# A change to a kernel

A Trainium2 kernel in Tile for eight cores. Each change is traced through the code before it is run; then its result is given, and at the end why.

## The inputs

From the reference program:

~~~python
kernel_name = 'mk_sandwich_d1_jaxref_r4_604cac'
~~~

The reference program's inputs, by name, type and shape, before any split over the cores:

~~~text
L0_attn_x: bfloat16 [8, 512, 256]
L0_attn_log_A_real: bfloat16 [256, 64]
L0_attn_A_imag: bfloat16 [256, 64]
L0_attn_C_re: bfloat16 [256, 64]
L0_attn_C_im: bfloat16 [256, 64]
L0_attn_log_dt: bfloat16 [256]
L0_attn_D: bfloat16 [256]
L0_attn_ln_w: bfloat16 [256]
L0_attn_ln_b: bfloat16 [256]
L0_ffn_ln_g: bfloat16 [256]
L0_ffn_ln_b: bfloat16 [256]
L0_ffn_rW: bfloat16 [256, 8]
L0_ffn_rb: bfloat16 [8]
L0_ffn_W1: bfloat16 [8, 256, 512]
L0_ffn_b1: bfloat16 [8, 512]
L0_ffn_W2: bfloat16 [8, 512, 256]
L0_ffn_b2: bfloat16 [8, 256]
~~~

## The kernel

This version passes the check below.

~~~python
import contextlib
import numpy as np
import ml_dtypes
from concourse import bass, mybir
F32 = mybir.dt.float32
BF16 = mybir.dt.bfloat16
ALU = mybir.AluOpType
ACT = mybir.ActivationFunctionType
GROUPS = [list(range(8))]
CORES = ("core_a", "core_b", "hbm")
EPS = 1e-5
TWO_PI = 2.0 * np.pi
MAGIC = float(1.5 * 2**23)
def input_shard_spec():
    h = (CORES, None)
    return {
        "L0_attn_x": (CORES, None, None),
        "L0_attn_log_A_real": h,
        "L0_attn_A_imag": h,
        "L0_attn_C_re": h,
        "L0_attn_C_im": h,
        "L0_attn_log_dt": (CORES,),
        "L0_attn_D": (CORES,),
    }
def _bf(a):
    return np.ascontiguousarray(a).astype(ml_dtypes.bfloat16)
def _fwd(pos):
    f = np.arange(128)[None, :].astype(np.float64)
    re = np.cos(TWO_PI * f * pos / 256)
    im = -np.sin(TWO_PI * f * pos / 256)
    im[:, 0] = np.cos(np.pi * pos[:, 0])
    return np.concatenate([re, im], axis=1)
def _c0():
    c = np.zeros((128, 84))
    c[:32, 0:32] = np.eye(32)
    c[:, 32:48] = 32.0 * np.arange(16)
    c[:, 48] = 1.0
    c[:, 49:81] = np.arange(32)
    return _bf(c)
def _cdft():
    m = np.arange(128)[:, None].astype(np.float64)
    f = m
    mt = m.T
    g1 = 2 * np.cos(TWO_PI * f * mt / 256) / 256
    g1[0] = 1.0 / 256
    g2 = -g1
    g2[0] = np.cos(np.pi * mt[0]) / 256
    g3 = -2 * np.sin(TWO_PI * f * mt / 256) / 256
    g3[0] = 0
    return _bf(np.concatenate([_fwd(m), g1, g2, g3, np.eye(128)], axis=1))
def _cph():
    b = np.arange(32)[:, None].astype(np.float64)
    c = np.zeros((64, 4, 256))
    for o in range(4):
        c[:32, o] = _fwd(128.0 + 32 * o + b)
        c[32:, o] = _fwd(32.0 * o + b)
    return _bf(c.reshape(64, 1024))
def kernel(tc, ins, outs):
    nc = tc.nc
    V, S, G, T = nc.vector, nc.scalar, nc.gpsimd, nc.tensor
    I = {k.replace("L0_attn_", "a_").replace("L0_ffn_", "f_"): v for k, v in ins.items()}
    out = outs[0]
    c0_d = nc.inline_tensor(_c0(), name="c0t")
    cd_d = nc.inline_tensor(_cdft(), name="cdft")
    cp_d = nc.inline_tensor(_cph(), name="cph")
    with (
        tc.sbuf_pool(name="sb", bufs=1) as sb,
        tc.sbuf_pool(name="wk", bufs=2) as wk,
        tc.psum_pool(name="psA", bufs=3) as psA,
        tc.psum_pool(name="psB", bufs=2) as psB,
        tc.psum_pool(name="psC", bufs=2) as psC,
        tc.psum_pool(name="psY", bufs=1) as psY,
    ):
        def pa(shape, dt=F32, name="pa"):
            return psA.tile(shape, dt, name=name, tag="A")
        def pb(shape, dt=F32, name="pb"):
            return psB.tile(shape, dt, name=name, tag="B")
        def py(shape, dt=F32, name="py"):
            return psY.tile(shape, dt, name=name, tag="Y")
        def pc(shape, dt=F32, name="pc"):
            return psC.tile(shape, dt, name=name, tag="C")
        def st(shape, dt=F32, name="t"):
            return sb.tile(shape, dt, name=name, tag=name)
        prm = [st([32, 64], BF16, f"prm{i}") for i in range(4)]
        c0 = st([128, 84], BF16, "c0")
        ldt = st([128, 16], BF16, "ldt")
        x = st([128, 4, 256], BF16, "x")
        dd = st([64, 32], BF16, "dd")
        cd = st([128, 768], BF16, "cd")
        cp = st([64, 4, 256], BF16, "cp")
        nc.gpsimd.dma_start(
            out=ldt[:], in_=I["a_log_dt"][:].rearrange("(g d) -> g d", g=2).unsqueeze(1).to_broadcast([2, 64, 16])
        )
        nc.sync.dma_start(out=prm[0][:], in_=I["a_log_A_real"][:, :])
        nc.scalar.dma_start(out=c0[:], in_=c0_d[:, :])
        nc.sync.dma_start(out=prm[1][:], in_=I["a_A_imag"][:, :])
        nc.sync.dma_start(out=prm[2][:], in_=I["a_C_re"][:, :])
        nc.sync.dma_start(out=prm[3][:], in_=I["a_C_im"][:, :])
        nc.gpsimd.dma_start(out=x[:], in_=I["a_x"][0].rearrange("(c p) h -> p c h", p=128))
        nc.sync.dma_start(out=cd[:], in_=cd_d[:, :])
        nc.sync.dma_start(out=cp[:], in_=cp_d[:, :].rearrange("p (o f) -> p o f", o=4))
        nc.sync.dma_start(out=dd[32:33, :], in_=I["a_D"][:].unsqueeze(0))
        lnw = st([128, 256], BF16, "lnw")
        lnb = st([128, 256], BF16, "lnb")
        nc.sync.dma_start(out=lnw[:], in_=I["a_ln_w"][:].partition_broadcast(128))
        nc.sync.dma_start(out=lnb[:], in_=I["a_ln_b"][:].partition_broadcast(128))
        bt = st([36, 128], BF16, "bt")
        nc.sync.dma_start(out=bt[0:32, :], in_=I["f_b1"][:, :].rearrange("e (j p) -> (e j) p", p=128))
        nc.sync.dma_start(out=bt[32:34, :], in_=I["f_ln_g"][:].rearrange("(k p) -> k p", p=128))
        nc.sync.dma_start(out=bt[34:36, :], in_=I["f_ln_b"][:].rearrange("(k p) -> k p", p=128))
        b2 = st([8, 256], BF16, "b2")
        nc.sync.dma_start(out=b2[:], in_=I["f_b2"][:, :])
        rw = st([128, 2, 8], BF16, "rw")
        nc.sync.dma_start(out=rw[:], in_=I["f_rW"][:, :].rearrange("(k p) e -> p k e", p=128))
        rb = st([128, 8], BF16, "rb")
        nc.sync.dma_start(out=rb[:], in_=I["f_rb"][:].partition_broadcast(128))
        w = st([128, 8, 2048], BF16, "w")
        w1 = w[:, :, 0:1024].rearrange("p e (k f) -> p e k f", k=2)
        w2 = w[:, :, 1024:2048].rearrange("p e (j h) -> p e j h", j=4)
        first = 5
        def weights(lo, hi):
            for e in range(lo, hi):
                nc.sync.dma_start(out=w1[:, e], in_=I["f_W1"][e].rearrange("(k p) f -> p k f", p=128))
                nc.sync.dma_start(out=w2[:, e], in_=I["f_W2"][e].rearrange("(j p) h -> p j h", p=128))
        weights(0, first)
        id32 = c0[0:32, 0:32]
        fa = cd[:, 0:256]
        g1, g2, g3, ident = (cd[:, 256 + 128 * i : 384 + 128 * i] for i in range(4))
        halfpi = st([128, 1], name="halfpi")
        V.memset(halfpi[:], TWO_PI / 4)
        mhalf = st([128, 4], name="mhalf")
        V.memset(mhalf[:], -0.5)
        dum = st([128, 4], name="dum")
        order = contextlib.ExitStack()
        ET = mybir.EngineType
        order.enter_context(tc.manual_schedule(engines={ET.DVE, ET.Activation, ET.Pool}))
        S.activation(dum[:, 0:1], halfpi[:], ACT.Exp)
        def stats(src, name, n):
            mv = st([128, n, 2], name=name + "mv")
            for i in range(n):
                s6 = wk.tile([128, 6], F32, name=name + "s6", tag="s6", bufs=8)
                V.bn_stats(s6[:], src(i))
                V.bn_aggr(mv[:, i, :], s6[:])
            return mv
        last_pow = [None]
        def rsq(mv, name, n, scale=1.0, eps=EPS):
            r = st([128, n], name=name + "r")
            ve = st([128, n], name=name + "ve")
            V.tensor_scalar(ve[:], mv[:, :, 1], scale, eps, ALU.mult, ALU.add)
            last_pow[0] = G.tensor_tensor(r[:], ve[:], mhalf[:, 0:n], ALU.pow)
            return r
        pT = pc([128, 4, 16], name="pT")
        pT2 = pc([128, 4, 16], name="pT2")
        for i in range(4):
            for g in range(2):
                T.matmul(
                    (pT if i < 2 else pT2)[64 * g : 64 * g + 64, i, :],
                    lhsT=prm[i][:],
                    rhs=id32[:, 16 * g : 16 * g + 16],
                    start=True,
                    stop=True,
                )
        dt = st([128, 16], name="dt")
        S.activation(dt[:], ldt[:], ACT.Exp)
        ea = st([128, 16], name="ea")
        S.activation(ea[:], pT[:, 0, :], ACT.Exp)
        u = st([128, 16], name="u")
        V.scalar_tensor_tensor(u[:], pT[:, 1, :], 1.0 / TWO_PI, dt[:], ALU.mult, ALU.mult)
        dre = st([128, 16], name="dre")
        V.scalar_tensor_tensor(dre[:], ea[:], -1.0, dt[:], ALU.mult, ALU.mult)
        idx = c0[:, 32:81].unsqueeze(1).to_broadcast([128, 16, 49])
        t = st([128, 16, 49], name="tph")
        V.tensor_tensor(t[:], u[:].unsqueeze(2).to_broadcast([128, 16, 49]), idx, ALU.mult)
        ra = st([128, 16, 49], name="ra")
        G.tensor_tensor(ra[:], dre[:].unsqueeze(2).to_broadcast([128, 16, 49]), idx, ALU.mult)
        c4 = st([128, 3, 16], name="c4")
        V.tensor_copy(c4[:, 0, :], pT[:, 1, :])
        V.tensor_copy(c4[:, 1:3, :], pT2[:, 2:4, :])
        aimc, cr, ci = (c4[:, i, :] for i in range(3))
        E = st([128, 16, 49], name="E")
        S.activation(E[:], ra[:], ACT.Exp)
        S.activation(dum[:, 1:2], E[:, 0, 0:1], ACT.Sin)
        rr = st([128, 16, 49], name="rr")
        V.tensor_scalar(rr[:], t[:], MAGIC, None, ALU.add)
        f = st([128, 16, 49], name="f")
        V.scalar_tensor_tensor(f[:], rr[:], MAGIC, t[:], ALU.subtract, ALU.subtract)
        af = st([128, 16, 49], name="af")
        V.scalar_tensor_tensor(af[:], f[:], -1.0, f[:], ALU.mult, ALU.max)
        cs = st([128, 2, 16, 49], name="cs")
        S.activation(cs[:, 1], f[:], ACT.Sin, scale=-TWO_PI * (1 - 1e-6))
        S.activation(cs[:, 0], af[:], ACT.Sin, bias=halfpi[:], scale=-TWO_PI * (1 - 1e-6))
        S.activation(dum[:, 2:3], cs[:, 0, 0, 0:1], ACT.Gelu)
        a2 = st([128, 2, 16], name="a2")
        G.tensor_tensor(a2[:, 0, :], ea[:], ea[:], ALU.mult)
        G.tensor_tensor(a2[:, 1, :], aimc, aimc, ALU.mult)
        q = st([128, 4, 16], name="q")
        G.tensor_tensor(q[:, 0, :], ci, aimc, ALU.mult)
        G.tensor_tensor(q[:, 1, :], cr, ea[:], ALU.mult)
        G.tensor_tensor(q[:, 2, :], ci, ea[:], ALU.mult)
        G.tensor_tensor(q[:, 3, :], cr, aimc, ALU.mult)
        den = st([128, 16], name="den")
        G.tensor_tensor(den[:], a2[:, 0, :], a2[:, 1, :], ALU.add)
        qq = st([128, 2, 16], name="qq")
        G.tensor_tensor(qq[:, 0, :], q[:, 0, :], q[:, 1, :], ALU.subtract)
        G.tensor_tensor(qq[:, 1, :], q[:, 2, :], q[:, 3, :], ALU.add)
        inv = st([128, 16], name="inv")
        V.reciprocal(inv[:], den[:])
        qr = st([128, 16], name="qr")
        V.scalar_tensor_tensor(qr[:], qq[:, 0, :], 2.0, inv[:], ALU.mult, ALU.mult)
        qi = st([128, 16], name="qi")
        V.scalar_tensor_tensor(qi[:], qq[:, 1, :], -2.0, inv[:], ALU.mult, ALU.mult)
        mv1 = st([128, 4, 2], name="mv1")
        def xstats(cs_):
            for c in cs_:
                s6 = wk.tile([128, 6], F32, name="s6", tag="s6", bufs=8)
                V.bn_stats(s6[:], x[:, c, :])
                V.bn_aggr(mv1[:, c, :], s6[:])
        xstats((0,))
        ecs = st([128, 2, 16, 17], name="ecs")
        R = st([128, 2, 16, 2, 32], BF16, "R")
        for c, eng in ((1, V), (0, G)):
            V.tensor_tensor(ecs[:, c], cs[:, c, :, 0:17], E[:, :, 0:17], ALU.mult)
            eng.tensor_tensor(R[:, c, :, 0], cs[:, c, :, 17:49], E[:, :, 17:49], ALU.mult)
            S.copy(R[:, c, :, 1], R[:, c, :, 0])
        nr = ecs[:, 0, :, 16:17].rearrange("p h o -> p (h o)")
        ni = ecs[:, 1, :, 16:17].rearrange("p h o -> p (h o)")
        al = st([128, 4, 16], name="al")
        V.tensor_tensor(al[:, 1, :], ni, qi[:], ALU.mult)
        V.tensor_tensor(al[:, 3, :], ni, qr[:], ALU.mult)
        V.scalar_tensor_tensor(al[:, 0, :], nr, 1.0, qr[:], ALU.subtract, ALU.mult)
        V.scalar_tensor_tensor(al[:, 2, :], nr, 1.0, qi[:], ALU.subtract, ALU.mult)
        ab = st([128, 2, 16], name="ab")
        V.tensor_tensor(ab[:, 0, :], al[:, 0, :], al[:, 1, :], ALU.subtract)
        V.tensor_tensor(ab[:, 1, :], al[:, 2, :], al[:, 3, :], ALU.add)
        m1 = st([128, 2, 16, 16], name="m1")
        m2 = st([128, 2, 16, 16], name="m2")
        for i, m in enumerate((m1, m2)):
            V.tensor_tensor(
                m[:], ecs[:, :, :, 0:16], ab[:, i, :].unsqueeze(1).unsqueeze(3).to_broadcast([128, 2, 16, 16]), ALU.mult
            )
        L = st([128, 2, 16, 16], BF16, "L")
        V.tensor_tensor(L[:, 0], m1[:, 0], m2[:, 1], ALU.subtract)
        V.scalar_tensor_tensor(L[:, 1], m1[:, 1], -1.0, m2[:, 0], ALU.mult, ALU.subtract)
        xstats((1, 2, 3))
        r1 = rsq(mv1, "n1", 4)
        x1 = st([128, 4, 256], BF16, "x1")
        def xnorm(cs_):
            for c in cs_:
                V.tensor_scalar(x1[:, c, :], x[:, c, :], mv1[:, c, 0:1], r1[:, c : c + 1], ALU.subtract, ALU.mult)
        dd1 = st([64, 32], BF16, "dd1")
        G.tensor_scalar(dd1[32:33, :], dd[32:33, :], 1.0, None, ALU.add)
        kb = st([64, 16, 32], BF16, "kb")
        G.memset(kb[0:32, 0:4, :], 0.0)
        for g in range(2):
            pk = pc([64, 16, 16], name="pk")
            rows = slice(64 * g, 64 * g + 64)
            for h in range(16):
                for c in range(2):
                    T.matmul(
                        pk[:, h, :],
                        lhsT=R[rows, c, h].rearrange("p g b -> p (g b)"),
                        rhs=L[rows, c, h, :],
                        start=(c == 0),
                        stop=(c == 1),
                    )
            hs = slice(16 * g, 16 * g + 16)
            V.tensor_copy(kb[0:32, 4:16, hs], pk[0:32, :, 0:12].rearrange("p h a -> p a h"))
            S.copy(kb[32:64, :, hs], pk[32:64].rearrange("p h a -> p a h"))
        pf = [pc([128, 128], name=f"pf{c}") for c in range(2)]
        for c in range(2):
            for o in range(4):
                T.matmul(
                    pf[c][:],
                    lhsT=cp[:, o, c * 128 : c * 128 + 128],
                    rhs=kb[:, o : o + 13 : 4, :],
                    start=(o == 0),
                    stop=False,
                    skip_group_check=True,
                )
            T.matmul(
                pf[c][:, 0:32],
                lhsT=cp[32:33, 0, c * 128 : c * 128 + 128],
                rhs=dd1[32:33, :],
                start=False,
                stop=True,
                skip_group_check=True,
            )
        xf = st([128, 3, 4, 256], BF16, "xf")
        def spectrum(half):
            hs = slice(2 * half, 2 * half + 2)
            for c in range(2):
                p = pc([128, 2, 256], name="pxf")
                T.matmul(p[:], lhsT=fa[:, c * 128 : c * 128 + 128], rhs=x1[:, hs, :], start=True, stop=True)
                S.copy(xf[:, c, hs, :], p[:])
            G.tensor_copy(xf[:, 2, hs, :], xf[:, 0, hs, :])
        ks = st([128, 2, 128], BF16, "ks")
        V.tensor_copy(ks[:, 0], pf[0][:])
        S.copy(ks[:, 1], pf[1][:])
        xnorm(range(4))
        kall = st([128, 8, 256], BF16, "kall")
        with tc.collective(replica_groups=GROUPS, shared_outs=[kall[:]], sems=1) as cc:
            (recv,) = cc.sems
            inc = cc.remote_dma_broadcast_einops(
                kall[:], ks[:].rearrange("p c n -> p (c n)"), remote_sem=recv, repeat="R p f -> S p R f"
            )
            cc.wait_inc(recv, inc, acquire=[kall[:]])
        spectrum(0)
        spectrum(1)
        S.copy(w[0:1, first:8, 0:2048:1024], kall[0:1, 0 : 8 - first, 0:2])
        weights(first, 8)
        pbt = pa([128, 36], name="pbt")
        T.matmul(pbt[:], lhsT=bt[:], rhs=ident[0:36, 0:36], start=True, stop=True)
        cols = st([128, 36], name="cols")
        S.copy(cols[:], pbt[:])
        kv = kall[:].rearrange("p r (c d h) -> p c d r h", c=2, d=4)
        x2 = st([128, 4, 256], F32, "x2")
        acc = st([128, 4, 256], F32, "acc")
        inverse = ((g1, g2), (g3, g3))
        def conv(c0_, n):
            y = py([128, n, 256], name="y")
            last = c0_ + n - 1
            steps = []
            def products(d, w, c, pr, lo, k):
                (G if d >= 2 else V).tensor_tensor(
                    pr[:, c].rearrange("p n (r h) -> p n r h", r=8),
                    xf[:, w + c, lo : lo + k, :].rearrange("p n (r h) -> p n r h", r=8),
                    kv[:, c, d].unsqueeze(1).to_broadcast([128, k, 8, 32]),
                    ALU.mult,
                )
            def pair(d, w, pr, lo):
                (G if d >= 2 else V).tensor_tensor(
                    pr[:, :, 0].rearrange("p c (r h) -> p c r h", r=8),
                    xf[:, w : w + 2, lo, :].rearrange("p c (r h) -> p c r h", r=8),
                    kv[:, :, d],
                    ALU.mult,
                )
            def invert(d, w, c, pr, k):
                T.matmul(
                    y[:, n - k : n, :],
                    lhsT=inverse[w][c],
                    rhs=pr[:, c],
                    start=(d == 0 and w == 0 and c == 0),
                    stop=(d == last and w == 1 and c == 1),
                    skip_group_check=True,
                )
            def step(d, w, c, box):
                lo = max(c0_ - d, 0)
                k = last - d - lo + 1
                if c == 0:
                    box.append(wk.tile([128, 2, k, 256], BF16, name="pr", tag=f"pr{k}{d >= 2}", bufs=6))
                pr = box[0]
                if k == 1:
                    if c == 0:
                        pair(d, w, pr, lo)
                        invert(d, w, 0, pr, k)
                        invert(d, w, 1, pr, k)
                else:
                    products(d, w, c, pr, lo, k)
                    invert(d, w, c, pr, k)
            for d in range(last + 1):
                k = last - d - max(c0_ - d, 0) + 1
                for w in range(2):
                    box = []
                    for c in range(2 if k > 1 else 1):
                        steps.append(lambda d=d, w=w, c=c, box=box: step(d, w, c, box))
            return y, steps
        pending = []
        marks = {}
        def fill(k):
            for _ in range(min(k, len(pending))):
                pending.pop(0)()
        def chain(c0_, n, y, nm):
            mv2 = stats(lambda i: y[:, i, :], nm + "n2", n)
            r2 = rsq(mv2, nm + "n2", n)
            tt = st([128, n, 256], F32, nm + "tt")
            for i in range(n):
                V.scalar_tensor_tensor(tt[:, i, :], y[:, i, :], mv2[:, i, 0:1], lnw[:], ALU.subtract, ALU.mult)
            for i in range(n):
                V.scalar_tensor_tensor(tt[:, i, :], tt[:, i, :], r2[:, i : i + 1], lnb[:], ALU.mult, ALU.add)
            mv3 = stats(lambda i: tt[:, i, :], nm + "n3", n)
            r3 = rsq(mv3, nm + "n3", n)
            fill(2)
            xs = st([128, n, 256], F32, nm + "xs")
            for i in range(n):
                V.scalar_tensor_tensor(xs[:, i, :], tt[:, i, :], r3[:, i : i + 1], x[:, c0_ + i, :], ALU.mult, ALU.add)
            mv4 = stats(lambda i: xs[:, i, :], nm + "n4", n)
            r4b = rsq(mv4, nm + "n4b", n, 1.0 + EPS, EPS * EPS)
            marks[nm + "pow"] = last_pow[0]
            fill(2)
            z0 = st([128, n, 256], BF16, nm + "z0")
            for i in range(n):
                marks[nm] = V.tensor_scalar(
                    z0[:, i, :], xs[:, i, :], mv4[:, i, 0:1], r4b[:, i : i + 1], ALU.subtract, ALU.mult
                )
            zT = st([128, 2, n * 128], BF16, nm + "zT")
            for k in range(2):
                pz = pc([128, n * 128], BF16, name="pz")
                for i in range(n):
                    T.transpose(pz[:, i * 128 : i * 128 + 128], z0[:, i, k * 128 : k * 128 + 128], ident)
                S.activation(zT[:, k, :], pz[:], ACT.Identity, bias=cols[:, 34 + k : 35 + k], scale=cols[:, 32 + k : 33 + k])
            r4 = rsq(mv4, nm + "n4", n)
            fill(3)
            c3 = st([128, n], name=nm + "c3")
            G.tensor_tensor(c3[:], mv3[:, :, 0], r3[:], ALU.mult)
            for i in range(n):
                G.tensor_scalar(
                    acc[:, c0_ + i, :], xs[:, i, :], mv4[:, i, 0:1], r4[:, i : i + 1], ALU.subtract, ALU.mult
                )
                G.tensor_scalar(x2[:, c0_ + i, :], xs[:, i, :], c3[:, i : i + 1], None, ALU.subtract)
            return zT
        def router(c0_, n, zT, nm):
            pl = pc([128, n, 8], name="pl")
            for i in range(n):
                for k in range(2):
                    T.matmul(pl[:, i, :], lhsT=zT[:, k, i * 128 : i * 128 + 128], rhs=rw[:, k, :], start=(k == 0), stop=(k == 1))
            sp = [128, n, 8]
            lg = st(sp, name=nm + "lg")
            V.tensor_tensor(lg[:], pl[:], rb[:].unsqueeze(1).to_broadcast(sp), ALU.add)
            mx = st(sp, name=nm + "mx")
            for i in range(n):
                V.max(mx[:, i, :], lg[:, i, :])
            sh = st(sp, name=nm + "sh")
            V.tensor_tensor(sh[:], lg[:], mx[:, :, 0:1].to_broadcast(sp), ALU.subtract)
            th = st(sp, name=nm + "th")
            S.activation(th[:], sh[:], ACT.Tanh, scale=0.5)
            om = st(sp, name=nm + "om")
            V.tensor_scalar(om[:], th[:], -1.0, 1.0, ALU.mult, ALU.add)
            V.reciprocal(om[:], om[:])
            ex = st(sp, name=nm + "ex")
            em = st(sp, name=nm + "em")
            Z = st([128, n], name=nm + "Z")
            s2 = st([128, n], name=nm + "s2")
            for i in range(n):
                V.scalar_tensor_tensor(ex[:, i], th[:, i], 1.0, om[:, i], ALU.add, ALU.mult, accum_out=Z[:, i : i + 1])
            for i in range(n):
                V.scalar_tensor_tensor(
                    em[:, i], lg[:, i], mx[:, i, 1:2], ex[:, i], ALU.is_ge, ALU.mult, accum_out=s2[:, i : i + 1]
                )
            dn = st([128, n], name=nm + "dn")
            V.scalar_tensor_tensor(dn[:], Z[:], 1e-8, s2[:], ALU.mult, ALU.max)
            V.reciprocal(dn[:], dn[:])
            wt = st(sp, name=nm + "wt")
            V.tensor_tensor(wt[:], em[:], dn[:].unsqueeze(2).to_broadcast(sp), ALU.mult)
            return wt
        def bias2(c0_, n, wt, nm):
            wtb = st([128, n, 8], BF16, nm + "wtb")
            V.tensor_copy(wtb[:], wt[:])
            pw = pc([8, n * 128], BF16, name="pw")
            for i in range(n):
                T.transpose(pw[:, i * 128 : i * 128 + 128], wtb[:, i, :], ident)
            wT = st([8, n * 128], BF16, nm + "wT")
            V.tensor_copy(wT[:], pw[:])
            pq = pc([128, n, 256], name="pq")
            for i in range(n):
                T.matmul(pq[:, i, :], lhsT=wT[:, i * 128 : i * 128 + 128], rhs=b2[:], start=True, stop=True)
            hs = slice(c0_, c0_ + n)
            V.tensor_tensor(acc[:, hs, :], acc[:, hs, :], pq[:], ALU.add)
        def hidden(n, e, zT):
            hid = wk.tile([128, 4, n * 128], BF16, name="hid", tag=f"hid{n}", bufs=8)
            for j in range(4):
                ph = pa([128, 256], name="ph")[:, 0 : n * 128]
                for k in range(2):
                    T.matmul(ph, lhsT=w1[:, e, k, j * 128 : j * 128 + 128], rhs=zT[:, k, :], start=(k == 0), stop=(k == 1))
                S.activation(hid[:, j, :], ph, ACT.Gelu, bias=cols[:, e * 4 + j : e * 4 + j + 1])
            return hid
        def project(c0_, i, e, hid, wt):
            po = pb([128, 256], name="po")
            for j in range(4):
                T.matmul(po[:], lhsT=hid[:, j, i * 128 : i * 128 + 128], rhs=w2[:, e, j, :], start=(j == 0), stop=(j == 3))
            a = acc[:, c0_ + i, :]
            V.scalar_tensor_tensor(a, po[:], wt[:, i, e : e + 1], a, ALU.mult, ALU.add)
        ov = out[:, :, :].rearrange("b (c p) h -> p b c h", p=128)
        def finish(c):
            nm = f"c{c}"
            a = acc[:, c, :]
            mv5 = stats(lambda i: a, nm + "n5", 1)
            r5 = rsq(mv5, nm + "n5", 1)
            fin = st([128, 256], BF16, nm + "fin")
            V.tensor_scalar(a, a, mv5[:, 0, 0:1], None, ALU.subtract)
            V.scalar_tensor_tensor(fin[:], a, r5[:], x2[:, c, :], ALU.mult, ALU.add)
            every = st([128, 8, 256], BF16, nm + "every")
            with tc.collective(replica_groups=GROUPS, shared_outs=[every[:]], sems=1) as cc:
                (recv,) = cc.sems
                inc = cc.remote_dma_broadcast_einops(every[:], fin[:], remote_sem=recv, repeat="R p f -> S p R f")
                cc.wait_inc(recv, inc, acquire=[every[:]])
            for b in (0, 4):
                nc.sync.dma_start(out=ov[:, b : b + 4, c], in_=every[:, b : b + 4])
        y, steps = conv(0, 1)
        for f_ in steps:
            f_()
        y1, pending = conv(1, 1)
        z0_ = chain(0, 1, y, "p0")
        fill(99)
        order.close()
        wt0 = router(0, 1, z0_, "p0")
        z1_ = chain(1, 1, y1, "p1")
        with tc.issue_after(marks["p0"].ins), tc.issue_after(marks["p0pow"].ins):
            y2, pending = conv(2, 2)
            fill(99)
        wt1 = router(1, 1, z1_, "p1")
        for e in range(8):
            project(0, 0, e, hidden(1, e, z0_), wt0)
            if e == 2:
                z2_ = chain(2, 2, y2, "p2")
            if e == 5:
                bias2(0, 1, wt0, "p0")
        finish(0)
        for e in range(8):
            project(1, 0, e, hidden(1, e, z1_), wt1)
            if e == 1:
                wt2 = router(2, 2, z2_, "p2")
            if e == 5:
                bias2(1, 1, wt1, "p1")
        finish(1)
        order.enter_context(tc.manual_schedule(engines={ET.Pool}))
        hids = []
        for e in range(8):
            hids.append(hidden(2, e, z2_))
            project(2, 0, e, hids[e], wt2)
            if e == 4:
                bias2(2, 2, wt2, "p2")
        finish(2)
        for e in range(8):
            project(2, 1, e, hids[e], wt2)
        finish(3)
        order.close()
~~~

## The check

Each version is built for the chip and then run in the instruction-level simulator with its race detector on. The run must end, and the outputs must be finite and agree with the reference within bounds. A version can fail by a data race, a semaphore race, a deadlock, NaN or inf, wrong values, a read of memory that it has not written, or a refusal by the build. The simulator fills memory that was never written with NaN and refuses most reads of bytes that still belong to an earlier tile. Tile gives a tile its slot at its first write; tiles of one tag take their slots in the order in which the code first writes them, while other ready work may be reordered; a deadlock over slots is found when the kernel is built.

## Change 1, to the kernel above

~~~diff
--- before.py
+++ after.py
@@ -319,7 +319,7 @@
         def conv(c0_, n):
             y = py([128, n, 256], name="y")
             last = c0_ + n - 1
-            steps = []
+            steps, psteps = [], []
             def products(d, w, c, pr, lo, k):
                 (G if d >= 2 else V).tensor_tensor(
                     pr[:, c].rearrange("p n (r h) -> p n r h", r=8),
@@ -362,16 +362,21 @@
                 for w in range(2):
                     box = []
                     for c in range(2 if k > 1 else 1):
-                        steps.append(lambda d=d, w=w, c=c, box=box: step(d, w, c, box))
-            return y, steps
+                        (psteps if d >= 2 else steps).append(lambda d=d, w=w, c=c, box=box: step(d, w, c, box))
+            return y, steps, psteps
         pending = []
-        marks = {}
+        marks, later = {}, {}
+        ppending = []
+        def pfill(k):
+            for _ in range(min(k, len(ppending))):
+                ppending.pop(0)()
         def fill(k):
             for _ in range(min(k, len(pending))):
                 pending.pop(0)()
         def chain(c0_, n, y, nm):
             mv2 = stats(lambda i: y[:, i, :], nm + "n2", n)
             r2 = rsq(mv2, nm + "n2", n)
+            pfill(1)
             tt = st([128, n, 256], F32, nm + "tt")
             for i in range(n):
                 V.scalar_tensor_tensor(tt[:, i, :], y[:, i, :], mv2[:, i, 0:1], lnw[:], ALU.subtract, ALU.mult)
@@ -379,6 +384,7 @@
                 V.scalar_tensor_tensor(tt[:, i, :], tt[:, i, :], r2[:, i : i + 1], lnb[:], ALU.mult, ALU.add)
             mv3 = stats(lambda i: tt[:, i, :], nm + "n3", n)
             r3 = rsq(mv3, nm + "n3", n)
+            pfill(1)
             fill(2)
             xs = st([128, n, 256], F32, nm + "xs")
             for i in range(n):
@@ -400,13 +406,16 @@
                 S.activation(zT[:, k, :], pz[:], ACT.Identity, bias=cols[:, 34 + k : 35 + k], scale=cols[:, 32 + k : 33 + k])
             r4 = rsq(mv4, nm + "n4", n)
             fill(3)
-            c3 = st([128, n], name=nm + "c3")
-            G.tensor_tensor(c3[:], mv3[:, :, 0], r3[:], ALU.mult)
             for i in range(n):
                 G.tensor_scalar(
                     acc[:, c0_ + i, :], xs[:, i, :], mv4[:, i, 0:1], r4[:, i : i + 1], ALU.subtract, ALU.mult
                 )
-                G.tensor_scalar(x2[:, c0_ + i, :], xs[:, i, :], c3[:, i : i + 1], None, ALU.subtract)
+            def residual():
+                c3 = st([128, n], name=nm + "c3")
+                G.tensor_tensor(c3[:], mv3[:, :, 0], r3[:], ALU.mult)
+                for i in range(n):
+                    G.tensor_scalar(x2[:, c0_ + i, :], xs[:, i, :], c3[:, i : i + 1], None, ALU.subtract)
+            later[nm] = residual
             return zT
         def router(c0_, n, zT, nm):
             pl = pc([128, n, 8], name="pl")
@@ -443,6 +452,7 @@
             V.tensor_tensor(wt[:], em[:], dn[:].unsqueeze(2).to_broadcast(sp), ALU.mult)
             return wt
         def bias2(c0_, n, wt, nm):
+            later[nm]()
             wtb = st([128, n, 8], BF16, nm + "wtb")
             V.tensor_copy(wtb[:], wt[:])
             pw = pc([8, n * 128], BF16, name="pw")
@@ -485,18 +495,21 @@
                 cc.wait_inc(recv, inc, acquire=[every[:]])
             for b in (0, 4):
                 nc.sync.dma_start(out=ov[:, b : b + 4, c], in_=every[:, b : b + 4])
-        y, steps = conv(0, 1)
+        y, steps, _ = conv(0, 1)
         for f_ in steps:
             f_()
-        y1, pending = conv(1, 1)
+        y1, pending, _ = conv(1, 1)
         z0_ = chain(0, 1, y, "p0")
         fill(99)
+        wt0 = router(0, 1, z0_, "p0")
         order.close()
-        wt0 = router(0, 1, z0_, "p0")
+        order.enter_context(tc.manual_schedule(engines={ET.Pool}))
+        y2, steps, ppending = conv(2, 2)
         z1_ = chain(1, 1, y1, "p1")
-        with tc.issue_after(marks["p0"].ins), tc.issue_after(marks["p0pow"].ins):
-            y2, pending = conv(2, 2)
-            fill(99)
+        with tc.issue_after(marks["p0"].ins):
+            for f_ in steps:
+                f_()
+        pfill(99)
         wt1 = router(1, 1, z1_, "p1")
         for e in range(8):
             project(0, 0, e, hidden(1, e, z0_), wt0)
@@ -512,7 +525,6 @@
             if e == 5:
                 bias2(1, 1, wt1, "p1")
         finish(1)
-        order.enter_context(tc.manual_schedule(engines={ET.Pool}))
         hids = []
         for e in range(8):
             hids.append(hidden(2, e, z2_))
~~~

### Trace

1. The diff, hunk by hunk.
 - `conv` now builds `steps` and `psteps`.
 - The step builder puts d >= 2 into `psteps` and returns three values. This touches PSUM tag Y (one buffer) and the tags `pr{k}True`.
 - `ppending`, `pfill` and `later` are new.
 - `chain` gains `pfill(1)` after `r2` and again after `r3`.
 - The `c3` and `x2` writes move into `residual()`, stored in `later[nm]`.
 - `bias2` begins with `later[nm]()`.
 - At the top level, `router(0, ...)` moves before `order.close()`. A Pool-only manual schedule opens there, and `conv(2, 2)` is called before `chain(1, 1, y1, "p1")`. The `steps` run after that chain, then `pfill(99)`, and the `p0pow` edge is gone.
 - The later `enter_context` for Pool is removed.

2. Residual move. `x2` is read in `finish(c)` through `x2[:, c, :]`. Chunk 0 is written by `bias2(0, 1, wt0, "p0")` at e == 5, before `finish(0)`. Chunk 1 is written by `bias2(1, ...)` before `finish(1)`. Chunks 2 and 3 are written by `bias2(2, 2, ...)` at e == 4, before `finish(2)` and `finish(3)`. The closure holds that chain's own `c0_`, and its `xs`, `mv3` and `r3`, all persistent tiles with a tag per name. `G.tensor_scalar` and `G.tensor_tensor` touch SBUF only. Every first read has a writer under the right name.

3. Router move. `router(0, 1, z0_, "p0")` reads `z0_`, `rw` and `rb`, all produced earlier. With DVE and Activation in manual order, its vector operations follow the conv(1) products from `fill(99)`, and none of those needs a router result. No cycle arises.

4. Contents of the lists for `conv(2, 2)`: last = 3, n = 2.
 - d = 0: lo = 2, k = 2, four steps.
 - d = 1: lo = 1, k = 2, four steps.
 - d = 2: lo = 0, k = 2, four psteps (w 0 and 1, c 0 and 1).
 - d = 3: lo = max(-1, 0) = 0, k = 1, two psteps through `pair`.
 So `steps` has 8 entries and `ppending` has 6. For `conv(0, 1)` and `conv(1, 1)` the largest d is 0 or 1, so the discarded third list is empty. No product is dropped there.

5. Does the slot of tag Y deadlock? `y2` has the same single buffer as `y1`. The first `pfill(1)` in chain p1 comes after `stats(lambda i: y[:, i, :], ...)` but before `V.scalar_tensor_tensor(tt[:, i, :], y[:, i, :], ...)`. The step's matmul is the first write to `y2`, so it waits for the release of `y1`, which includes that later `tt` read. The `tt` read needs `mv2`, `lnw` and `y1`, none of which depends on the waiting matmul. On Pool, the product writes `pr` and does not need slot Y. The next Pool instruction is the `r3` pow, which can follow. The two d = 2 boxes use 2 of 6 slots of tag `pr2True`, and d = 3 uses 2 of `pr1True`. The wait therefore resolves.

6. Does accumulation into `y2` still begin with its start matmul? `invert` has `start=(d == 0 and w == 0 and c == 0)`. That call sits in `steps`, which run only after `chain(1, 1, y1, "p1")` returns. Inside that chain `ppending` is already the `y2` list. The first `pfill(1)` runs d = 2, w = 0, c = 0, and the second runs d = 2, w = 0, c = 1. Both issue `T.matmul(y[:, 0:2, :], ..., start=False)`. The order of writes into `y2` is thus: d2w0c0 (start False), d2w0c1 (start False), d0w0c0 (start True), the other 7 of d = 0 and 1, then d2w1c0, d2w1c1 and the d = 3 pairs.

7. Could the matmuls be reordered so that the start comes first? All are TensorE writes to the same 2 KiB of `y2`, and Tile tracks write-after-write dependencies, so the code order stands. The Trainium skill's PSUM page says matmul writes land in issue order.

8. Effect on the bits. By the PSUM page, a matmul without the first flag adds where the bit is set and overwrites where it is clear. `y1` set bits on columns 0 to 255 only, its own start having cleared the bank. So the two early matmuls add onto `y1`'s old sums in columns 0 to 255 and overwrite columns 256 to 511. Then d0w0c0 with `start=True` covers `y[:, 0:2, :]`, all 512 columns, clears the bits and overwrites. The old `y1` data disappears, and so do both d = 2, w = 0 products. `skip_group_check=True` leaves the group check silent.

9. What remains in `y2`: d = 0, d = 1, d = 2 with w = 1 only, and d = 3. Chunks 2 and 3 lose the `g1`/`g2` part of the lag-2 block, whose `g3` half is still added. All the numbers stay finite, since every final element is overwritten by the start matmul and then summed. The error goes through three normalisations, the router and the experts for chunks 2 and 3. A choice of expert may change with it.

10. Might the early accumulate be refused as a read of `y1`'s bytes? It does add to a tile slot previously held by `y1`, so a refusal there is possible. Whether the accumulate of a matmul counts as such a read is not shown in the printed lines. The lost terms follow in any case.

11. Remaining places. `issue_after(marks["p0"].ins)` names a DVE instruction already traced. The `p0pow` edge was only a Pool ordering. The last `order.close()` closes the Pool schedule. These close.

12. Forecast. The ordering of start and accumulate in `y2` is broken on every schedule: two of the lag-2 matmuls precede the start and are wiped. The likely outcome is finite but wrong values in chunks 2 and 3. The lesser alternative is a refusal of the early accumulate onto `y1`'s bytes.

Verdict before the run: it gives wrong values (chance of passing: 4 in 100).

### Result

The version read memory that it had not written, or went out of bounds.

~~~text
concourse.bass_interp.WorkerFailure: Worker process crashed during simulation: 1 (exit code 1), 2 (exit code 1), 3 (exit code 1), 4 (exit code 1), 5 (exit code 1), 6 (exit code 1), 7 (exit code 1), 8 (exit code 1)
Worker 1 raised RuntimeError: Attempt to read data for psum tensor y_487 (id: 17) accessed memory that's potentially conflicting with
- y_399 (line 79, id: 13)
(The other workers' errors are in this exception's `raised`, and on stderr.)
~~~

## Trying a fix

Steps 6, 8 and 10 found this: `y_487` (id 17) is `y2`, read by the unflagged d = 2 accumulate while its bytes still belong to `y_399` (id 13, line 79), likely `y1`. The first matmul issued must carry `start`; the early `pfill(1)` calls can stay.

~~~diff
--- before.py
+++ after.py
@@ -320,5 +320,5 @@
             y = py([128, n, 256], name="y")
             last = c0_ + n - 1
-            steps, psteps = [], []
+            steps, psteps, opened = [], [], []
             def products(d, w, c, pr, lo, k):
                 (G if d >= 2 else V).tensor_tensor(
@@ -340,8 +340,9 @@
                     lhsT=inverse[w][c],
                     rhs=pr[:, c],
-                    start=(d == 0 and w == 0 and c == 0),
+                    start=not opened,
                     stop=(d == last and w == 1 and c == 1),
                     skip_group_check=True,
                 )
+                opened.append(d)
             def step(d, w, c, box):
                 lo = max(c0_ - d, 0)
~~~

The first matmul of `conv(2, 2)` now starts the group; with k = 2 it writes all 512 columns, so the other products, d = 0 included, add onto it. For the other two calls d = 0 still comes first. The stop stays on the last pair. Flags change no slot or dependency, and the failing version already built, so a slot deadlock is unlikely. The main risk is a later fault in the longer Pool manual schedule that the crash hid. Chance of passing: 88 in 100.

The patched version passed the check.

The pass confirms that the refused accumulate was the only fault the check met. The patch cures it, and was not run on a chip: `start=not opened` makes the first `y2` matmul overwrite all 512 columns, so no lag-2 sum is wiped. It adds no wait and keeps both early `pfill(1)` calls; each product is still summed into `y2` once, in another order than in the kernel before the change. No other printed group needs mending.

## Why change 1 failed

The check's own rule decides: the simulator refuses most reads of bytes that still belong to an earlier tile, and an accumulate reads where the written-bit is set. On a chip, by the Trainium skill's PSUM page, the later start would overwrite both early lag-2 sums (not run). Before the change, `fill(99)` ran `conv(2, 2)` in list order, so d = 0 came first and carried the start.

The trace in hindsight. Step 10 left open what could be settled: "Whether the accumulate of a matmul counts as such a read is not shown in the printed lines." Step 8 had already found that the matmuls "add onto `y1`'s old sums in columns 0 to 255". An add needs the stored value, and the check refuses most reads of an earlier tile's bytes, an accumulate's among them. The two together decide the case on the first early matmul. Step 12 then ranked the loss of terms above the refusal, although the refusal is met first.

Steps 4 and 6 hold on recount: 8 steps, 6 psteps, two matmuls before the start. Step 8 is right about columns 0 to 255 and about the loss, but not that both early matmuls overwrite columns 256 to 511: the first sets the bits there, so the second adds. In the patched version the first of the two carries the start, so nothing is lost.

Step 3 names the wrong call. `conv(1, 1)` has four steps, which the `fill(2)` calls inside `chain(0, 1, y, "p0")` have already run, so `fill(99)` finds nothing left. Its conclusion stands.

To carry over. When a change splits an accumulation group's matmuls into separately issued lists, check that the first one issued is the one with the start flag; if an accumulate comes first into a reused PSUM slot where the earlier tile left written-bits set, expect the simulator to refuse it as a read of the earlier tile before any wrong value is compared.
